# A gated FFN and three further layers with per-sequence LoRA adapters

A Trainium2 kernel in raw Bass, and a series of changes to it. Each change is traced through the code, then its result is given.

The kernel sends 1024 tokens through four residual layers, in token halves of 512 and pairs of 256. In the main products each fp32 operand is split into a high part, written by the scalar engine, and a low part, written by the vector engine, and the tensor engine sums three matmul passes per product in PSUM. A LoRA path first computes a low-rank result into PSUM; the scalar and vector engines scale and split it into `t_rows`, and a second matmul adds it to the layer's group, which in L1 holds nothing else. The engines are ordered by counting semaphores: `low_done`, `t_half_signed` and `t_ready` carry the low-rank results, `group_done` and `x_summed` the finished groups and their sums. `ORDER` and `BANKS` fix the sequence and the PSUM bank of all 32 groups, except that the last group's second pair goes to bank 6, and `bank_free` gives the `x_summed` count at which a bank may be used again.

## The inputs

The reference program's inputs, by name, type and shape:

~~~text
x: float32 [8, 128, 512]
itok_B_2_6: int32 [8]
itok_B_3_7: int32 [8]
itok_B_0_2: int32 [8]
itok_B_6_15: int32 [8]
L0_cond_W_gate: float32 [1376, 512]
L0_cond_W_up: float32 [1376, 512]
L0_cond_W_down: float32 [512, 1376]
L0_cond_A_gate: float32 [1, 16, 16, 512]
L0_cond_B_gate: float32 [1, 16, 1376, 16]
L0_cond_A_up: float32 [1, 16, 16, 512]
L0_cond_B_up: float32 [1, 16, 1376, 16]
L0_cond_A_down: float32 [1, 16, 16, 1376]
L0_cond_B_down: float32 [1, 16, 512, 16]
L1_cond_A: float32 [8, 512, 16]
L1_cond_B: float32 [8, 16, 512]
L2_cond_W: float32 [512, 512]
L2_cond_lora_A: float32 [5, 512, 32]
L2_cond_lora_B_w: float32 [512, 32]
L3_cond_base_weight: float32 [512, 512]
L3_cond_base_bias: float32 [512]
L3_cond_lora_A_w: float32 [32, 16, 512]
L3_cond_lora_B_w: float32 [32, 512, 16]
~~~

## The kernel

This version passes the check below. Parts that the changes do not touch are left out, as marked.

~~~python
from contextlib import ExitStack
import concourse.bass as bass
from concourse import mybir
F32 = mybir.dt.float32
F32R = mybir.dt.float32r
ALU = mybir.AluOpType
ACT = mybir.ActivationFunctionType
DVE_ENGINE = mybir.EngineType.DVE
ACT_ENGINE = mybir.EngineType.Activation
PE_ENGINE = mybir.EngineType.PE
SP_ENGINE = mybir.EngineType.SP
POOL_ENGINE = mybir.EngineType.Pool
P = 128
BATCH, SEQ, HID, FFN = 8, 128, 512, 1376
TOK = BATCH * SEQ
KT = HID // P
FT = -(-FFN // P)
FPAD = FT * P
HALF = TOK // 2
PAIRS = BATCH // 2
PT = 2 * SEQ
RANK = 16
COPIES = 4
DOWN_TILES = KT * FT
PER_CHUNK = 8
CHUNK = PER_CHUNK * P
DOWN_CHUNKS = -(-DOWN_TILES // PER_CHUNK)
CHUNKS = FT + DOWN_CHUNKS
B_BLOCKS = FT + KT // 2
L0_SCALE, L2_SCALE = 0.5, 0.5
ADAPTERS = {"l0": 16, "l1": 8, "l2": 5, "l3": 32}
def lora_chain_kernel(nc, x_t, weights, indices, gu_a, up_b, down_a, l1_b, l1_a, l2_w, l2_a, l2_b,
                      l3_w, l3_a, l3_b, bias, row_signs, out):
    ctx = ExitStack()
    with ctx:
        def sb(name, shape, dt=F32):
            return ctx.enter_context(nc.sbuf_tensor(name, shape, dt))
        def sem(name):
            return ctx.enter_context(nc.semaphore(name))
# ... lines 40 to 46 left out
        def freed(tile, n, h):
            return act_hl[:, tile:tile + n, :, h * HALF:(h + 1) * HALF].rearrange("p a s t -> p (a s) t")
# ... lines 49 to 86 left out
        banks = ctx.enter_context(nc.psum_tensor("banks", [P, 8, 512], F32))
# ... lines 88 to 129 left out
        LATE = {"l1_b": 1, "l1_a": 2, "l2_w": 3, "l2_a": 4, "l2_b": 5, "l3_w": 5 + KT,
                "l3_a": 5 + 2 * KT, "l3_b": 5 + 2 * KT + PAIRS}
        LOW_GATE_UP = range(1, 1 + PAIRS)
        LOW_DOWN = PAIRS + 1
        LOW_L1, LOW_L2, LOW_L3 = [[PAIRS + 2 + n for n in both] for both in ((0, 2), (1, 3), (4, 5))]
        DOWN, L1, L2, L3 = range(4)
        ORDER = [(DOWN, ht, h) for ht in range(KT - 1) for h in range(2)] + [(DOWN, KT - 1, 0)] + \
            [(L1, ht, 0) for ht in range(KT)] + [(DOWN, KT - 1, 1)] + [(L1, ht, 1) for ht in range(KT)] + \
            [(layer, ht, h) for layer in (L2, L3) for h in range(2) for ht in range(KT)]
        BANKS = [0, 1, 2, 3, 4, 0, 1] + [3, 4, 0, 1] + [2] + [4, 0, 1, 2] + [7, 3, 4, 0, 1, 2, 7, 3] + \
            [4, 0, 1, 2, 7, 3, 4, 0]
        PLACE = {g: n for n, g in enumerate(ORDER)}
        GU_A_BY_POOL = 4
        PIECES_BEFORE_A = 7
        LOW_BANK, L2_LOW_BANK = 5, 6
        def count(layer, ht, h):
            return PLACE[(layer, ht, h)] + 1
        def bank(layer, ht, h):
            return banks[:, BANKS[PLACE[(layer, ht, h)]], :]
        def bank_free(layer, ht, h):
            n = PLACE[(layer, ht, h)]
            return max([m + 1 for m in range(n) if BANKS[m] == BANKS[n]], default=0)
        def half_of(h):
            return slice(h * HALF, (h + 1) * HALF)
        def pair_of(pair):
            return slice(pair * PT, (pair + 1) * PT)
        def cols_view(cols):
            v = cols.rearrange("p (b r g) -> p b r g", r=RANK, g=COPIES)
            return v[:, :, :, 0:3], v[:, :, :, 3]
        def gate_up_values(pair):
            return (banks[:, 4 + pair, :].rearrange("p (w t) -> p w t", w=2),
                    t_rows[:, 2 * pair * PT:(2 * pair + 2) * PT].rearrange("p (w t) -> p w t", w=2))
        def l2_t(quarter, h, blk):
            return t_rows[32 * quarter:32 * quarter + 32, half_of(h)].rearrange(
                "p (a t) -> p a t", t=PT)[:, :, blk * SEQ:(blk + 1) * SEQ]
        def l2_low(row, blk):
            return banks[row:row + 32, L2_LOW_BANK, :].rearrange(
                "p (a t) -> p a t", t=PT)[:, :, blk * SEQ:(blk + 1) * SEQ]
        OUT_PARTS = [(ht, half_of(h)) for h in range(2) for ht in range(KT)][:-1] + \
            [(KT - 1, pair_of(pair)) for pair in (PAIRS - 2, PAIRS - 1)]
        FIRST_OUT = count(L3, 0, 0)
        def out_bank(ht, tokens):
            return banks[:, L2_LOW_BANK, :] if (ht, tokens) == OUT_PARTS[-1] else \
                bank(L3, ht, tokens.start // HALF)
        block = ctx.enter_context(nc.Block())
        def load_adapters(eng, engine_type, layer, name):
            at = layer * BATCH
            return nc.values_load_multi_w_load_instructions(
                indices[0:1, at:at + BATCH], engines=[engine_type], min_val=0,
                max_val=ADAPTERS[name] - 1)[1]
        def gather_rows(eng, table, adapter, raw, landed):
            for b in range(BATCH):
                src = table(adapter[b])
                rows = slice(64 * (b % 2), 64 * (b % 2) + 64)
                eng.dma_start(raw[rows, b // 2, :], src.unsqueeze(1).broadcast_to(
                    [RANK, COPIES, src.shape[-1]])).then_inc(landed, 16)
        def gather_cols(table, adapter, raw_of, landed, eng, batches=range(BATCH)):
            for b in batches:
                src = table[bass.ds(adapter[b], 1)]
                src = src.rearrange("a p k r -> (a p) k r") if len(src.shape) == 4 else \
                    src.rearrange("a p c -> (a p) c")
                eng.dma_start(raw_of(b), src).then_inc(landed, 16)
        def gu_a_raw_of(b):
            return gu_a_raw[:, b, :, :, :].rearrange("p w k r -> p (w k r)")
        @block.sync
        def _(sp):
            def x_piece(c):
                h, k = divmod(c, KT)
                sp.dma_start(x_res[:, k, half_of(h)], x_t[k, :, half_of(h)]).then_inc(x_piece_landed[c], 16)
            for k in range(KT):
                sp.dma_start(w_raw[:, 0, k * 256:(k + 1) * 256],
                             weights[0, :, k * 256:(k + 1) * 256]).then_inc(w_piece_landed[k], 16)
                x_piece(k)
            for c in range(KT, KT + 4):
                x_piece(c)
            sp.dma_start(w_raw[:, 1, :], weights[1]).then_inc(w_landed[1], 16)
            l0 = load_adapters(sp, SP_ENGINE, 0, "l0")
            def b_block(n):
                return lambda a: up_b[bass.ds(a, 1), n].rearrange("a r c -> (a r) c")
            for n in range(2):
                gather_rows(sp, b_block(n), l0, b_raw_at[n], b_landed[n])
            sp.wait_ge(piece_ready, KT)
            sp.dma_start(w_raw[:, 0, :], weights[2]).then_inc(w_landed[0], 16)
            with nc.Fori(0, (FT - 1) // 2, engines=[SP_ENGINE]) as i:
                for u in range(2):
                    sp.wait_ge(b_ready, 2 * i + (1 + u))
                    gather_rows(sp, lambda a: up_b[bass.ds(a, 1), bass.ds(2 * i + (2 + u), 1)].rearrange(
                        "a n r c -> (a n r) c"), l0, b_raw_at[u], b_landed[u])
                    sp.wait_ge(w_ready, 2 * i + (1 + u))
                    sp.dma_start(w_raw[:, (1 + u) % 2, :], weights[bass.ds(2 * i + (3 + u), 1)].rearrange(
                        "a p c -> (a p) c")).then_inc(w_landed[(1 + u) % 2], 16)
            sp.wait_ge(b_ready, B_BLOCKS - 2)
            gather_rows(sp, b_block(B_BLOCKS - 1), l0, b_raw_at[0], b_landed[0])
            for n in range(FT + 2, CHUNKS):
                sp.wait_ge(w_ready, n - 2)
                sp.dma_start(w_raw[:, n % 2, :], weights[n]).then_inc(w_landed[n % 2], 16)
                if n == FT + 2:
                    sp.wait_ge(act_ready, 2 * FT)
                    sp.wait_ge(b_ready, B_BLOCKS - 1)
                    sp.dma_start(silu_out[:, :], l2_w).then_inc(late_landed["l2_w"], 16)
                    sp.wait_ge(down_a_ready, FT)
                    sp.dma_start(l2_b_raw, l2_b).then_inc(late_landed["l2_b"], 16)
            sp.wait_ge(w_ready, CHUNKS - 1)
            sp.dma_start(w_raw[:, :, :].rearrange("p a b -> p (a b)"), l3_w).then_inc(
                late_landed["l3_w"], 16)
            for n, (ht, tokens) in enumerate(OUT_PARTS):
                sp.wait_ge(x_summed, FIRST_OUT + n)
                sp.dma_start(out[ht, :, tokens], x_res[:, ht, tokens]).then_inc(out_stored, 16)
            sp.wait_ge(out_stored, 16 * len(OUT_PARTS))
        @block.gpsimd
        def _(pool):
            l0 = load_adapters(pool, POOL_ENGINE, 0, "l0")
            gather_cols(gu_a, l0, gu_a_raw_of, gu_a_landed[0], pool, range(GU_A_BY_POOL))
            pool.dma_start(sign_col[:, :], row_signs).then_inc(signs_landed, 16)
            pool.dma_start(bias_col[:, :], bias).then_inc(bias_landed, 16)
            gather_cols(down_a, l0, lambda b: down_a_raw[:, b, :, :].rearrange(
                "p f r -> p (f r)"), down_a_landed, pool)
            l1 = load_adapters(pool, POOL_ENGINE, 1, "l1")
            pool.wait_ge(gu_a_ready, 1)
            gather_rows(pool, lambda a: l1_a[bass.ds(a, 1)].rearrange("a r o -> (a r) o"), l1, l1_a_raw,
                        late_landed["l1_a"])
            pool.wait_ge(down_a_ready, FT)
            gather_cols(l1_b, l1, lambda b: l1_b_raw[:, b, :, :].rearrange("p k r -> p (k r)"),
                        late_landed["l1_b"], pool)
            l2 = load_adapters(pool, POOL_ENGINE, 2, "l2")
            pool.wait_ge(b_ready, B_BLOCKS)
            gather_cols(l2_a, l2, lambda b: l2_a_raw[:, :, b // 2, 32 * (b % 2):32 * (b % 2) + 32], late_landed["l2_a"], pool)
            l3 = load_adapters(pool, POOL_ENGINE, 3, "l3")
            pool.wait_ge(late_ready, LATE["l1_b"])
            gather_cols(l3_a, l3, lambda b: l3_a_raw[:, b, :, :].rearrange("p k r -> p (k r)"),
                        late_landed["l3_a"], pool)
            pool.wait_ge(late_ready, LATE["l1_a"])
            gather_rows(pool, lambda a: l3_b[bass.ds(a, 1)].rearrange("a r o -> (a r) o"), l3, l3_b_raw,
                        late_landed["l3_b"])
        @block.scalar
        def _(act):
            def hi(dst, src):
                return nc.scalar.activation(dst, src, ACT.Copy)
            def signed(dst, src, sign):
                return nc.scalar.activation(dst, src, ACT.Copy, scale=sign)
            act.wait_ge(scratch_zeroed, 1)
            nc.scalar.activation(scratch[:, :], scratch[:, :], ACT.Silu)
            l0 = load_adapters(act, ACT_ENGINE, 0, "l0")
            for c in range(2 * KT):
# ... lines 274 to 285 left out
                act.wait_ge(x_piece_landed[c], 16)
                hi(x_hl[:, 0, k, half_of(h)], x_res[:, k, half_of(h)]).then_inc(x_piece_hi, 1)
                if c < BATCH - GU_A_BY_POOL:
                    gather_cols(gu_a, l0, gu_a_raw_of, gu_a_landed[1], act, [GU_A_BY_POOL + c])
            act.wait_ge(signs_landed, 16)
            act.wait_ge(sign_scaled, 1)
            def b_block_signed(slot, landed):
                act.wait_ge(b_landed[slot], landed)
                signed(b_rows[:, slot, :, :], b_raw_at[slot], b_sign).then_inc(b_signed, 1)
            def down_a_split(ft, slot):
                his, _ = cols_view(down_a_cols[:, slot, :, :].rearrange("p a c -> p (a c)"))
                hi(his, down_a_raw[:, :, ft, :].unsqueeze(3).broadcast_to(
                    [P, BATCH, RANK, 3])).then_inc(down_a_hi, 1)
            def t_split(row_half, dst, src, sign):
                rows = slice(64 * row_half, 64 * row_half + 64)
                return signed(dst[rows], src[rows], sign[rows])
            def ffn_half(ft, h, step, first):
                act.wait_ge(gate_up_done, step + 1)
                if not first:
                    act.wait_ge(act_ready, step - 1)
                nc.scalar.activation(silu_out[:, half_of(h)], banks[:, 2 * h, :], ACT.Silu).then_inc(
                    silu_done, 1)
            def ffn_hi(ft, h, step):
                act.wait_ge(product_done, step + 1)
                hi(act_hl[:, ft, 0, half_of(h)], silu_out[:, half_of(h)]).then_inc(act_hi, 1)
            def weights_hi(slot, landed):
                act.wait_ge(w_landed[slot], landed)
                hi(w_hl[:, slot, 0, :], w_raw[:, slot, :]).then_inc(w_hi, 1)
# ... lines 314 to 316 left out
            for pair in range(PAIRS):
                act.wait_ge(low_done, LOW_GATE_UP[pair])
                gu_low, gu_t = gate_up_values(pair)
                for r in range(2):
# ... lines 321 to 329 left out
            with nc.Fori(0, (FT - 1) // 2, engines=[ACT_ENGINE]) as i:
                for u in range(2):
                    ft, slot = 2 * i + (1 + u), (1 + u) % 2
                    ft_at = bass.ds(ft, 1)
                    def act_at(h):
                        return act_hl[:, ft_at, 0, half_of(h)].rearrange("p a t -> p (a t)")
                    for h in range(2):
# ... lines 337 to 351 left out
                        act.wait_ge(product_done, step + 1)
                        hi(act_at(h), silu_out[:, half_of(h)]).then_inc(act_hi, 1)
            weights_hi(0, 16 * (FT + 1) // 2)
            act.wait_ge(low_done, LOW_DOWN)
            down_t = t_rows[:, 0:PAIRS * PT].rearrange("p (a t) -> p a t", t=PT)
            for r in range(2):
                at = slice(r * SEQ, (r + 1) * SEQ)
                t_split(r, down_t[:, :, at], banks[:, 4:8, at], t_sign_half).then_inc(t_half_signed, 1)
            def down_chunk_hi(c):
                act.wait_ge(down_chunk_used, c - 1)
                n = FT + c
                slot = n % 2
                act.wait_ge(w_landed[slot], 16 * ((n + 1) // 2))
                m = min(PER_CHUNK, DOWN_TILES - c * PER_CHUNK) * P
                hi(w_hl[:, slot, 0, 0:m], w_raw[:, slot, 0:m]).then_inc(w_hi, 1)
            def x_hi_part(base, ht, h):
                act.wait_ge(x_summed, count(base, ht, h))
                dst = x3_hl if base == L2 else x_hl
                hi(dst[:, 0, ht, half_of(h)], x_res[:, ht, half_of(h)]).then_inc(x_hi, 1)
            def cols_hi(cols, raw):
                his, _ = cols_view(cols)
                return hi(his, raw.unsqueeze(3).broadcast_to([P, BATCH, RANK, 3]))
            def rows_signed(name, rows, raw, gathers):
                act.wait_ge(late_landed[name], 16 * gathers)
                signed(rows, raw, b_sign).then_inc(late_hi, 1)
            def matrix_hi(name, dst, raw):
                act.wait_ge(late_landed[name], 16)
                hi(dst[:, :, 0, :], raw).then_inc(late_hi, 1)
            def low_signed(event, h):
                act.wait_ge(low_done, event)
                dst = t_rows[:, PAIRS * PT + h * HALF:PAIRS * PT + (h + 1) * HALF].rearrange(
                    "p (a t) -> p a t", t=PT)
                src = banks[:, LOW_BANK, :].rearrange("p (a t) -> p a t", t=PT)
                for r in range(2):
                    at = slice(r * SEQ, (r + 1) * SEQ)
                    t_split(r, dst[:, :, at], src[:, :, at], t_sign).then_inc(t_half_signed, 1)
            def l2_low_hi(event, h):
                act.wait_ge(low_done, event)
                for q in (0, 1, 3):
                    for blk in range(2):
                        src = 32 * blk + (64 if q == 3 else 0)
                        last = nc.scalar.activation(l2_t(q, h, blk), l2_low(src, blk), ACT.Copy,
                                                    scale=L2_SCALE)
                last.then_inc(t_half_signed, 2)
# ... lines 396 to 448 left out
        def _(dve):
            def lo(dst, src, hi_part):
                return nc.vector.tensor_tensor(dst, src, hi_part.bitcast(F32), ALU.subtract)
            def add_signed(rows, raw):
                return nc.vector.tensor_tensor(rows, raw, rows.bitcast(F32), ALU.add)
# ... lines 454 to 456 left out
            def cols_lo(cols, raw):
                his, los = cols_view(cols)
                return lo(los, raw, his[:, :, :, 0])
# ... lines 460 to 476 left out
            def b_block_add(n, slot):
                dve.wait_ge(b_signed, n + 1)
                add_signed(b_rows[:, slot, :, :], b_raw_at[slot]).then_inc(b_ready, 1)
            def t_add(rows, dst, src, scale):
                return nc.vector.scalar_tensor_tensor(out=dst[rows], in0=src[rows], scalar=scale,
                                                      in1=dst[rows].bitcast(F32), op0=ALU.mult,
                                                      op1=ALU.add)
            def weights_lo(slot, count, m=CHUNK):
                dve.wait_ge(w_hi, count)
                lo(w_hl[:, slot, 1, 0:m], w_raw[:, slot, 0:m], w_hl[:, slot, 0, 0:m]).then_inc(w_ready, 1)
            weights_lo(1, 1)
            b_block_add(0, 0)
            for pair in range(PAIRS):
                gu_low, gu_t = gate_up_values(pair)
                for r in range(2):
                    at = slice(r * SEQ, (r + 1) * SEQ)
                    dve.wait_ge(t_half_signed, 2 * pair + r + 1)
                    last = t_add(slice(64 * r, 64 * r + 64), gu_t[:, :, at], gu_low[:, :, at], L0_SCALE)
                last.then_inc(t_ready, 1)
            def product(h, step):
                dve.wait_ge(silu_done, step + 1)
                nc.vector.tensor_tensor(silu_out[:, half_of(h)], banks[:, 2 * h + 1, :],
                                        silu_out[:, half_of(h)], ALU.mult).then_inc(product_done, 1)
            for h in range(2):
                product(h, h)
                if h == 1:
                    b_block_add(1, 1)
                    dve.wait_ge(down_a_hi, 1)
                    cols_lo(down_a_cols[:, 0, :, :].rearrange("p a c -> p (a c)"),
                            down_a_raw[:, :, 0, :]).then_inc(down_a_ready, 1)
                dve.wait_ge(act_hi, h + 1)
                lo(act_hl[:, 0, 1, half_of(h)], silu_out[:, half_of(h)],
                   act_hl[:, 0, 0, half_of(h)]).then_inc(act_ready, 1)
            with nc.Fori(0, (FT - 1) // 2, engines=[DVE_ENGINE]) as i:
                for u in range(2):
                    ft, slot = 2 * i + (1 + u), (1 + u) % 2
                    ft_at = bass.ds(ft, 1)
                    for h in range(2):
                        step = 4 * i + (2 + 2 * u + h)
                        dve.wait_ge(silu_done, step + 1)
                        nc.vector.tensor_tensor(silu_out[:, half_of(h)], banks[:, 2 * h + 1, :],
                                                silu_out[:, half_of(h)], ALU.mult).then_inc(
                                                    product_done, 1)
                        if h == 0:
                            dve.wait_ge(w_hi, ft + 1)
                            lo(w_hl[:, 1 - slot, 1, :], w_raw[:, 1 - slot, :],
                               w_hl[:, 1 - slot, 0, :]).then_inc(w_ready, 1)
                        else:
                            dve.wait_ge(b_signed, ft + 2)
                            add_signed(b_rows[:, 1 - slot, :, :], b_raw_at[1 - slot]).then_inc(b_ready, 1)
                            dve.wait_ge(down_a_hi, ft + 1)
                            cols_lo(down_a_cols[:, slot, :, :].rearrange("p a c -> p (a c)"),
                                    down_a_raw[:, :, ft_at, :].rearrange(
                                        "p b f r -> p b (f r)")).then_inc(down_a_ready, 1)
                        dve.wait_ge(act_hi, step + 1)
                        lo(act_hl[:, ft_at, 1, half_of(h)].rearrange("p a t -> p (a t)"),
                           silu_out[:, half_of(h)],
                           act_hl[:, ft_at, 0, half_of(h)].rearrange("p a t -> p (a t)")).then_inc(
                               act_ready, 1)
            weights_lo(0, FT + 1)
            down_t = t_rows[:, 0:PAIRS * PT].rearrange("p (a t) -> p a t", t=PT)
            for r in range(2):
                at = slice(r * SEQ, (r + 1) * SEQ)
                dve.wait_ge(t_half_signed, 2 * (LOW_DOWN - 1) + r + 1)
                last = t_add(slice(64 * r, 64 * r + 64), down_t[:, :, at], banks[:, 4:8, at], L0_SCALE)
            last.then_inc(t_ready, 1)
            def down_chunk_lo(c):
                weights_lo((FT + c) % 2, FT + c, min(PER_CHUNK, DOWN_TILES - c * PER_CHUNK) * P)
            def x_sum(base, ht, h):
                dve.wait_ge(group_done, count(base, ht, h))
                nc.vector.tensor_tensor(x_res[:, ht, half_of(h)], bank(base, ht, h),
                                        x_res[:, ht, half_of(h)], ALU.add).then_inc(x_summed, 1)
            def x_lo_part(base, ht, h):
                dve.wait_ge(x_hi, count(base, ht, h))
                dst = x3_hl if base == L2 else x_hl
                lo(dst[:, 1, ht, half_of(h)], x_res[:, ht, half_of(h)],
                   dst[:, 0, ht, half_of(h)]).then_inc(x_ready, 1)
            def late(name):
                dve.wait_ge(late_hi, LATE[name])
            def x_groups(base, which):
                for i, (ht, h) in enumerate(which):
                    x_sum(base, ht, h)
                    if i:
                        x_lo_part(base, *which[i - 1])
                x_lo_part(base, *which[-1])
# ... lines 562 to 583 left out
            lo(l2_a_cols[:, :, :, 64:128], l2_a_raw, l2_a_cols[:, :, :, 0:64]).then_inc(late_ready, 1)
            def low_add(event, h):
                dst = t_rows[:, PAIRS * PT + h * HALF:PAIRS * PT + (h + 1) * HALF].rearrange(
                    "p (a t) -> p a t", t=PT)
                src = banks[:, LOW_BANK, :].rearrange("p (a t) -> p a t", t=PT)
                for r in range(2):
                    at = slice(r * SEQ, (r + 1) * SEQ)
                    dve.wait_ge(t_half_signed, 2 * (event - 1) + r + 1)
                    last = t_add(slice(64 * r, 64 * r + 64), dst[:, :, at], src[:, :, at], 1.0)
                last.then_inc(t_ready, 1)
            def l2_low_lo(event, h):
                dve.wait_ge(t_half_signed, 2 * event)
                for blk in range(2):
                    last = nc.vector.scalar_tensor_tensor(
                        out=l2_t(2, h, blk), in0=l2_low(32 * blk, blk), scalar=L2_SCALE,
                        in1=l2_t(blk, h, blk).bitcast(F32), op0=ALU.mult, op1=ALU.subtract)
                last.then_inc(t_ready, 1)
            low_add(LOW_L1[0], 0)
            late("l2_b")
            add_signed(l2_b_rows, l2_b_raw).then_inc(late_ready, 1)
            x_groups(L1, [(ht, 0) for ht in range(KT)])
            x_groups(DOWN, [(3, 1)])
            l2_low_lo(LOW_L2[0], 0)
            low_add(LOW_L1[1], 1)
            x_groups(L1, [(ht, 1) for ht in range(KT)])
            for ht in range(KT):
                x_sum(L2, ht, 0)
                dve.wait_ge(late_hi, LATE["l2_b"] + 1 + ht)
                lo(l3_w_hl[:, ht, 1, :], l3_w_raw[:, ht, :], l3_w_hl[:, ht, 0, :]).then_inc(late_ready, 1)
                x_lo_part(L2, ht, 0)
                if ht == 1:
                    l2_low_lo(LOW_L2[1], 1)
            for k in range(KT):
                dve.wait_ge(late_hi, LATE["l3_w"] + 1 + k)
                cols_lo(l3_a_cols[k], l3_a_raw[:, :, k, :]).then_inc(late_ready, 1)
            for ht in range(KT):
                x_sum(L2, ht, 1)
                dve.wait_ge(late_hi, LATE["l3_a"] + 1 + ht)
                add_signed(l3_b_rows[:, ht, :], l3_b_raw[:, ht, :]).then_inc(late_ready, 1)
                if ht == KT - 1:
                    low_add(LOW_L3[0], 0)
                x_lo_part(L2, ht, 1)
            dve.wait_ge(bias_landed, 16)
            for n, (ht, tokens) in enumerate(OUT_PARTS):
                h = tokens.start // HALF
                if (ht, h) == (2, 0):
                    low_add(LOW_L3[1], 1)
                dve.wait_ge(group_done, FIRST_OUT + n)
                nc.vector.scalar_tensor_tensor(
                    out=x_res[:, ht, tokens], in0=out_bank(ht, tokens)[:, 0:tokens.stop - tokens.start],
                    scalar=bias_col[:, ht:ht + 1], in1=x_res[:, ht, tokens],
                    op0=ALU.add, op1=ALU.add).then_inc(x_summed, 1)
        @block.tensor
        def _(pe):
            def passes(dst, w_hi_tile, w_lo_tile, m_hi, m_lo, start, stop=False):
                nc.tensor.matmul(dst, w_hi_tile, m_hi, start=start, stop=False)
                nc.tensor.matmul(dst, w_hi_tile, m_lo, start=False, stop=False)
                return nc.tensor.matmul(dst, w_lo_tile, m_hi, start=False, stop=stop)
            def x_tile(k, h, s, x=x_hl):
                return x[:, s, k, half_of(h)]
            def gate_up_k(slot, k, h):
                for w in range(2):
                    at = slice((2 * k + w) * P, (2 * k + w + 1) * P)
                    passes(banks[:, 2 * h + w, :], w_hl[:, slot, 0, at], w_hl[:, slot, 1, at],
                           x_tile(k, h, 0), x_tile(k, h, 1), k == 0, k == KT - 1)
            def gate_up_low(slot, h):
                for w in range(2):
                    for pair in range(2 * h, 2 * h + 2):
                        c0 = (pair % 2) * PT
                        last = nc.tensor.matmul(banks[:, 2 * h + w, c0:c0 + PT],
                                                b_rows[:, slot, pair, w * P:(w + 1) * P],
                                                t_rows[:, (2 * pair + w) * PT:(2 * pair + w + 1) * PT],
                                                start=False, stop=True, skip_group_check=True)
                last.then_inc(gate_up_done, 1)
            def down_low(act_of, slot):
                for pair in range(PAIRS):
                    for s in range(2):
                        last = nc.tensor.matmul(banks[:, 4 + pair, 0:PT], down_a_cols[:, slot, pair, :],
                                                act_of(s, pair), start=False, stop=True,
                                                skip_group_check=True)
                return last
            def gu_low_cols(h):
                for pair in range(2 * h, 2 * h + 2):
                    for w in range(2):
                        for k in range(KT):
                            for s in range(2):
                                last = nc.tensor.matmul(
                                    banks[:, 4 + pair, w * PT:(w + 1) * PT],
                                    gu_a_cols[:, w, k, pair * P:(pair + 1) * P],
                                    x_hl[:, s, k, pair_of(pair)], start=(k == 0 and s == 0),
                                    stop=(k == KT - 1 and s == 1))
                    last.then_inc(low_done, 1)
            pe.wait_ge(zeros_set, 1)
            for _ in range(18):
                nc.tensor.matmul(banks[:, 7, 0:PT], zeros[:, 0:P], zeros[:, :], start=True, stop=True)
            for c in range(KT + 3):
                pe.wait_ge(piece_ready, c + 1)
                gate_up_k(0, c % KT, c // KT)
            pe.wait_ge(gu_a_ready, 1)
            gu_low_cols(0)
            pe.wait_ge(piece_ready, 2 * KT)
            gu_low_cols(1)
            pe.wait_ge(t_ready, LOW_GATE_UP[PAIRS // 2 - 1])
            pe.wait_ge(b_ready, 1)
            gate_up_low(0, 0)
            for k in range(3, KT):
                gate_up_k(0, k, 1)
            pe.wait_ge(t_ready, LOW_GATE_UP[-1])
            gate_up_low(0, 1)
            for pair in range(PAIRS):
                nc.tensor.matmul(banks[:, 4 + pair, 0:PT], zeros[:, 0:P], zeros[:, :], start=True, stop=True)
            with nc.Fori(0, (FT - 1) // 2, engines=[PE_ENGINE]) as i:
                for u in range(2):
                    ft, slot = 2 * i + (1 + u), (1 + u) % 2
                    pe.wait_ge(w_ready, ft)
                    for h in range(2):
                        pe.wait_ge(product_done, 2 * ft + (h - 1))
                        for k in range(KT):
                            gate_up_k(slot, k, h)
                        if h == 0:
                            pe.wait_ge(b_ready, ft + 1)
                        gate_up_low(slot, h)
                        if h == 0:
# ... lines 707 to 711 left out
            def down_tile(t, halves, freed=None):
                ht, k = divmod(t, FT)
                c, at = divmod(t, PER_CHUNK)
                slot = (FT + c) % 2
                cols = slice(at * P, (at + 1) * P)
                if at == 0:
                    pe.wait_ge(w_ready, FT + c)
                for h in halves:
                    if k == 0 and ht < 2:
                        pe.wait_ge(product_done, 2 * FT - 1 + ht)
                    elif k == 0 and bank_free(DOWN, ht, h):
                        pe.wait_ge(x_summed, bank_free(DOWN, ht, h))
                    last = passes(bank(DOWN, ht, h), w_hl[:, slot, 0, cols], w_hl[:, slot, 1, cols],
                                  act_hl[:, k, 0, half_of(h)], act_hl[:, k, 1, half_of(h)], k == 0,
                                  k == FT - 1)
                if freed is not None:
                    last.then_inc(freed, 1)
            def low_rows(base, ht, h, rows_of, t_base):
                for pair in range(2 * h, 2 * h + 2):
                    c0 = (pair % 2) * PT
                    last = nc.tensor.matmul(bank(base, ht, h)[:, c0:c0 + PT], rows_of(pair),
                                            t_rows[:, t_base + pair * PT:t_base + (pair + 1) * PT],
                                            start=(base == L1 and pair % 2 == 0), stop=True,
                                            skip_group_check=True)
                last.then_inc(group_done, 1)
            def down_rows(ht, h):
                low_rows(DOWN, ht, h, lambda pair: b_rows[
                    :, (FT + ht // 2) % 2, pair, (ht % 2) * P:(ht % 2 + 1) * P], 0)
            for ht in range(KT - 1):
                for k in range(FT):
                    t = ht * FT + k
                    if t == 3:
                        pe.wait_ge(act_ready, 2 * FT)
                        pe.wait_ge(down_a_ready, FT)
                        down_low(lambda s, pair: act_hl[:, FT - 1, s, pair_of(pair)],
                                 (FT - 1) % 2).then_inc(low_done, 1)
                    down_tile(t, range(2), down_chunk_used if t % PER_CHUNK == PER_CHUNK - 1 else None)
                if ht == 0:
                    pe.wait_ge(t_ready, LOW_DOWN)
                    pe.wait_ge(b_ready, FT + 1)
                elif ht == 2:
                    pe.wait_ge(b_ready, B_BLOCKS)
                for h in range(2):
                    down_rows(ht, h)
            def low_cols(cols, h, x):
                for pair in range(2 * h, 2 * h + 2):
                    c0 = (pair % 2) * PT
                    for k in range(KT):
                        for s in range(2):
                            last = nc.tensor.matmul(banks[:, LOW_BANK, c0:c0 + PT],
                                                    cols[k][:, pair * P:(pair + 1) * P],
                                                    x[:, s, k, pair_of(pair)],
                                                    start=(k == 0 and s == 0),
                                                    stop=(k == KT - 1 and s == 1))
                last.then_inc(low_done, 1)
            def l1_groups(h):
                pe.wait_ge(t_ready, LOW_L1[h])
                for ht in range(KT):
                    pe.wait_ge(x_summed, bank_free(L1, ht, h))
                    low_rows(L1, ht, h, lambda pair: l1_a_rows[:, pair, ht * P:(ht + 1) * P], PAIRS * PT)
            for k in range(FT):
                down_tile((KT - 1) * FT + k, [0], act_tile_used)
            down_rows(KT - 1, 0)
            for k in range(FT):
                if k == 4:
                    pe.wait_ge(late_ready, LATE["l1_b"])
                    pe.wait_ge(x_ready, count(DOWN, KT - 1, 0))
                    low_cols(l1_b_cols, 0, x_hl)
                if k == 7:
# ... lines 781 to 784 left out
            def main(base, ht, h, w, x, tiles=range(KT)):
                cols = slice(ht * P, (ht + 1) * P)
                if tiles[0] == 0 and bank_free(base, ht, h):
                    pe.wait_ge(x_summed, bank_free(base, ht, h))
                for k in tiles:
                    passes(bank(base, ht, h), w[:, k, 0, cols], w[:, k, 1, cols],
                           x_tile(k, h, 0, x), x_tile(k, h, 1, x), k == 0, k == KT - 1)
            def l2_low_cols(h, tiles=range(KT)):
                for k in tiles:
                    pe.wait_ge(x_ready, count(L1, k, h))
                    for pair in range(2 * h, 2 * h + 2):
                        for s in range(2):
                            last = nc.tensor.matmul(
                                banks[:, L2_LOW_BANK, (pair % 2) * PT:(pair % 2 + 1) * PT],
                                l2_a_cols[:, k, pair, :], x_hl[:, s, k, pair_of(pair)],
                                start=(k == 0 and pair % 2 == 0 and s == 0), stop=True,
                                skip_group_check=True)
                if k == KT - 1:
                    last.then_inc(low_done, 1)
            def l2_main(ht, h, tiles=range(KT)):
                main(L2, ht, h, l2_w_hl, x_hl, tiles)
            def l2_rows(ht, h):
                pe.wait_ge(t_ready, LOW_L2[h])
                nc.tensor.matmul(bank(L2, ht, h), l2_b_rows[:, ht * P:(ht + 1) * P],
                                 t_rows[:, half_of(h)], start=False, stop=True,
                                 skip_group_check=True).then_inc(group_done, 1)
            def l3_group(ht, h):
                main(L3, ht, h, l3_w_hl, x3_hl)
                pe.wait_ge(late_ready, LATE["l3_b"])
                pe.wait_ge(t_ready, LOW_L3[h])
                low_rows(L3, ht, h, lambda pair: l3_b_rows[:, pair, ht * P:(ht + 1) * P], PAIRS * PT)
            pe.wait_ge(late_ready, LATE["l2_a"])
            for k in range(KT):
                l2_low_cols(0, [k])
                l2_main(0, 0, [k])
                if k == 0:
                    l2_main(1, 0, [k])
            pe.wait_ge(x_ready, count(DOWN, KT - 1, 1))
            low_cols(l1_b_cols, 1, x_hl)
            l2_main(1, 0, range(1, KT))
# ... lines 825 to 834 left out
            l2_main(1, 1)
            l2_rows(0, 1)
            l2_rows(1, 1)
            l2_main(2, 1)
            l2_rows(2, 1)
            l2_main(KT - 1, 1)
            l2_rows(KT - 1, 1)
            pe.wait_ge(late_ready, LATE["l3_a"])
            pe.wait_ge(x_ready, count(L2, KT - 1, 0))
            low_cols(l3_a_cols, 0, x3_hl)
            for ht in range(KT):
                l3_group(ht, 0)
                if ht == 1:
                    pe.wait_ge(x_ready, count(L2, KT - 1, 1))
                    low_cols(l3_a_cols, 1, x3_hl)
            for ht in range(KT - 1):
                l3_group(ht, 1)
            cols = slice((KT - 1) * P, KT * P)
            pe.wait_ge(x_summed, bank_free(L3, KT - 1, 1))
            for pair in (PAIRS - 2, PAIRS - 1):
                dst = out_bank(KT - 1, pair_of(pair))[:, 0:PT]
                for k in range(KT):
                    passes(dst, l3_w_hl[:, k, 0, cols], l3_w_hl[:, k, 1, cols],
                           x3_hl[:, 0, k, pair_of(pair)], x3_hl[:, 1, k, pair_of(pair)], k == 0)
                nc.tensor.matmul(dst, l3_b_rows[:, pair, cols],
                                 t_rows[:, (PAIRS + pair) * PT:(PAIRS + pair + 1) * PT],
                                 start=False, stop=True).then_inc(group_done, 1)
def kernel(**inputs):
    import numpy as np
    import concourse.bacc as bacc
    from concourse.bass_utils import run_bass_kernel_spmd
    a = {k: np.asarray(v) for k, v in inputs.items()}
    def pad_f(m, axis):
        widths = [(0, 0)] * m.ndim
        widths[axis] = (0, FPAD - FFN)
        return np.pad(m, widths)
    def cols_table(t):
        n, r, f = t.shape
        return t.reshape(n, r, f // P, P).transpose(0, 3, 2, 1)
    def gate_up_tiles(w):
        return pad_f(w, 0).reshape(FT, P, KT, P).transpose(0, 3, 2, 1)
    gu = np.stack([gate_up_tiles(a["L0_cond_W_gate"]), gate_up_tiles(a["L0_cond_W_up"])], 3)
# ... lines 877 to 881 left out
    def rows_ffn(t):
        return pad_f(t[0], 1).reshape(-1, FT, P, RANK).transpose(0, 1, 3, 2)
# ... lines 884 to 886 left out
    def square(w):
        return w.T.reshape(KT, P, HID).transpose(1, 0, 2).reshape(P, KT * HID)
# ... lines 889 to 892 left out
    data = {
# ... lines 894 to 905 left out
        "l2_b": np.tile(a["L2_cond_lora_B_w"].T, (COPIES, 1)),
# ... lines 907 to 914 left out
    for name, v in data.items():
        arrays[name] = np.ascontiguousarray(v)
        args.append(nc.dram_tensor(name, v.shape, mybir.dt.from_np(v.dtype), kind="ExternalInput").ap())
    out_t = nc.dram_tensor("out_t", (KT, P, TOK), F32, kind="ExternalOutput").ap()
# ... lines 919 to 923 left out
~~~

## The check

Each version is built for the chip and then run in the instruction-level simulator with its race detector on. The run must end, and the outputs must be finite and agree with the reference within bounds. A version can fail by a data race (a PSUM bank conflict among them), a semaphore race, a deadlock, NaN or inf, wrong values, a read of memory that it has not written, or a refusal by the build. The simulator fills memory that was never written with NaN and refuses most reads of bytes that still belong to an earlier tile.

## Change 1, to the kernel above

~~~diff
--- before.py
+++ after.py
@@ -165,12 +165,6 @@
         def l2_low(row, blk):
             return banks[row:row + 32, L2_LOW_BANK, :].rearrange(
                 "p (a t) -> p a t", t=PT)[:, :, blk * SEQ:(blk + 1) * SEQ]
-        OUT_PARTS = [(ht, half_of(h)) for h in range(2) for ht in range(KT)][:-1] + \
-            [(KT - 1, pair_of(pair)) for pair in (PAIRS - 2, PAIRS - 1)]
-        FIRST_OUT = count(L3, 0, 0)
-        def out_bank(ht, tokens):
-            return banks[:, L2_LOW_BANK, :] if (ht, tokens) == OUT_PARTS[-1] else \
-                bank(L3, ht, tokens.start // HALF)
         block = ctx.enter_context(nc.Block())
         def load_adapters(eng, engine_type, layer, name):
             at = layer * BATCH
@@ -232,10 +226,11 @@
             sp.wait_ge(w_ready, CHUNKS - 1)
             sp.dma_start(w_raw[:, :, :].rearrange("p a b -> p (a b)"), l3_w).then_inc(
                 late_landed["l3_w"], 16)
-            for n, (ht, tokens) in enumerate(OUT_PARTS):
-                sp.wait_ge(x_summed, FIRST_OUT + n)
-                sp.dma_start(out[ht, :, tokens], x_res[:, ht, tokens]).then_inc(out_stored, 16)
-            sp.wait_ge(out_stored, 16 * len(OUT_PARTS))
+            for h in range(2):
+                for ht in range(KT):
+                    sp.wait_ge(x_summed, count(L3, ht, h))
+                    sp.dma_start(out[ht, :, half_of(h)], x_res[:, ht, half_of(h)]).then_inc(out_stored, 16)
+            sp.wait_ge(out_stored, 16 * 2 * KT)
         @block.gpsimd
         def _(pool):
             l0 = load_adapters(pool, POOL_ENGINE, 0, "l0")
@@ -624,15 +619,15 @@
                     low_add(LOW_L3[0], 0)
                 x_lo_part(L2, ht, 1)
             dve.wait_ge(bias_landed, 16)
-            for n, (ht, tokens) in enumerate(OUT_PARTS):
-                h = tokens.start // HALF
-                if (ht, h) == (2, 0):
-                    low_add(LOW_L3[1], 1)
-                dve.wait_ge(group_done, FIRST_OUT + n)
-                nc.vector.scalar_tensor_tensor(
-                    out=x_res[:, ht, tokens], in0=out_bank(ht, tokens)[:, 0:tokens.stop - tokens.start],
-                    scalar=bias_col[:, ht:ht + 1], in1=x_res[:, ht, tokens],
-                    op0=ALU.add, op1=ALU.add).then_inc(x_summed, 1)
+            for h in range(2):
+                for ht in range(KT):
+                    if (ht, h) == (2, 0):
+                        low_add(LOW_L3[1], 1)
+                    dve.wait_ge(group_done, count(L3, ht, h))
+                    nc.vector.scalar_tensor_tensor(
+                        out=x_res[:, ht, half_of(h)], in0=bank(L3, ht, h),
+                        scalar=bias_col[:, ht:ht + 1], in1=x_res[:, ht, half_of(h)],
+                        op0=ALU.add, op1=ALU.add).then_inc(x_summed, 1)
         @block.tensor
         def _(pe):
             def passes(dst, w_hi_tile, w_lo_tile, m_hi, m_lo, start, stop=False):
@@ -847,18 +842,8 @@
                 if ht == 1:
                     pe.wait_ge(x_ready, count(L2, KT - 1, 1))
                     low_cols(l3_a_cols, 1, x3_hl)
-            for ht in range(KT - 1):
+            for ht in range(KT):
                 l3_group(ht, 1)
-            cols = slice((KT - 1) * P, KT * P)
-            pe.wait_ge(x_summed, bank_free(L3, KT - 1, 1))
-            for pair in (PAIRS - 2, PAIRS - 1):
-                dst = out_bank(KT - 1, pair_of(pair))[:, 0:PT]
-                for k in range(KT):
-                    passes(dst, l3_w_hl[:, k, 0, cols], l3_w_hl[:, k, 1, cols],
-                           x3_hl[:, 0, k, pair_of(pair)], x3_hl[:, 1, k, pair_of(pair)], k == 0)
-                nc.tensor.matmul(dst, l3_b_rows[:, pair, cols],
-                                 t_rows[:, (PAIRS + pair) * PT:(PAIRS + pair + 1) * PT],
-                                 start=False, stop=True).then_inc(group_done, 1)
 def kernel(**inputs):
     import numpy as np
     import concourse.bacc as bacc
~~~

The last L3 group, computed and stored as two pair-wide parts in two banks, becomes one full-half `l3_group(KT - 1, 1)`, and `OUT_PARTS`, `FIRST_OUT` and `out_bank` go. Two things are to be checked: whether `group_done` and `x_summed` rise once per L3 group in the order `count(L3, ht, h)` assumes, and whether `main` starts that group only after its bank's previous sum has been read.

Every L3 group now ends in `low_rows`, whose `last.then_inc(group_done, 1)` runs once per call. `ORDER` puts the eight L3 groups at counts 25 to 32, `h` outside and `ht` inside, and the tensor engine calls `l3_group` in that order. The vector loop nests the same way, waits for `count(L3, ht, h)` and adds one to `x_summed` per group. The sync engine awaits the same counts for eight stores and ends at `16 * 2 * KT` = 128. Both semaphores match `count`.

`(L3, KT - 1, 1)` is entry 31 and uses bank 0. The last earlier entry on bank 0 is 25, `(L3, 1, 0)`, so `main` waits for `x_summed` at 26. The vector instruction that reads `bank(L3, 1, 0)` raises that count. The passes then overwrite all 512 columns, and two 256-column row matmuls add to them. The Trainium skill's TensorE page states that matmuls complete in program order, so `group_done` at 32 covers the whole group, and no later matmul writes bank 0.

Verdict: it passes the check.

Result: the version passed the check.

## Change 2, on top of change 1

~~~diff
--- before.py
+++ after.py
@@ -593,13 +593,13 @@
                         out=l2_t(2, h, blk), in0=l2_low(32 * blk, blk), scalar=L2_SCALE,
                         in1=l2_t(blk, h, blk).bitcast(F32), op0=ALU.mult, op1=ALU.subtract)
                 last.then_inc(t_ready, 1)
-            low_add(LOW_L1[0], 0)
+            low_add(4, 0)
             late("l2_b")
             add_signed(l2_b_rows, l2_b_raw).then_inc(late_ready, 1)
             x_groups(L1, [(ht, 0) for ht in range(KT)])
             x_groups(DOWN, [(3, 1)])
-            l2_low_lo(LOW_L2[0], 0)
-            low_add(LOW_L1[1], 1)
+            l2_low_lo(5, 0)
+            low_add(6, 1)
             x_groups(L1, [(ht, 1) for ht in range(KT)])
             for ht in range(KT):
                 x_sum(L2, ht, 0)
@@ -607,7 +607,7 @@
                 lo(l3_w_hl[:, ht, 1, :], l3_w_raw[:, ht, :], l3_w_hl[:, ht, 0, :]).then_inc(late_ready, 1)
                 x_lo_part(L2, ht, 0)
                 if ht == 1:
-                    l2_low_lo(LOW_L2[1], 1)
+                    l2_low_lo(7, 1)
             for k in range(KT):
                 dve.wait_ge(late_hi, LATE["l3_w"] + 1 + k)
                 cols_lo(l3_a_cols[k], l3_a_raw[:, :, k, :]).then_inc(late_ready, 1)
@@ -616,7 +616,7 @@
                 dve.wait_ge(late_hi, LATE["l3_a"] + 1 + ht)
                 add_signed(l3_b_rows[:, ht, :], l3_b_raw[:, ht, :]).then_inc(late_ready, 1)
                 if ht == KT - 1:
-                    low_add(LOW_L3[0], 0)
+                    low_add(8, 0)
                 x_lo_part(L2, ht, 1)
             dve.wait_ge(bias_landed, 16)
             for h in range(2):
~~~

On the vector engine, literal event numbers 4 to 8 replace the `LOW_L1`, `LOW_L2` and `LOW_L3[0]` entries passed to `low_add` and `l2_low_lo`. Two things are to be checked: whether each `t_half_signed` value that `low_add` awaits implies that `low_signed` has written that half of `t_rows`, and whether the value `l2_low_lo` awaits implies that `l2_low_hi` for the same half has finished.

`low_add` waits for `t_half_signed` at `2 * (event - 1) + r + 1`, which for event 4 is 7 and 8. The vector engine has already waited for 9 and 10 through `2 * (LOW_DOWN - 1) + r + 1`, so these waits pass at once. The first L1 half is event 6: `low_cols(l1_b_cols, 0, x_hl)` makes the sixth `low_done` increment, and its signed halves bring 11 and 12.

The first `t_add` can therefore read `LOW_BANK`, bank 5, while the 16 matmuls of `low_cols` write it. Later L1 groups cannot stand in as a signal, because `l1_groups(0)` waits for `t_ready` at 6, which this `low_add` itself raises. The Trainium skill's PSUM page states that the hardware does not arbitrate two engines in one bank and quadrant. `t_rows` need not be signed yet either.

`l2_low_lo(5, 0)` waits for 10, also reached already, while `l2_low_hi` for event 7 brings 14. It is unordered too, but stands behind `low_add(4, 0)` in the vector program, so bank 5 is met first.

Verdict: it fails with a data race.

Result: the version failed with a data race.

~~~text
PsumBankConflict: PSUM bank conflict (core 0): DVE READ(banks) and the earlier PE WRITE(banks) both use PSUM bank 5, partitions 0-31, and nothing orders them: the earlier instruction is PE instruction #1063 and engine DVE is only synchronized with PE instructions through #1047. Two engines may not access one 2048-byte PSUM bank within the same 32-partition quadrant at the same time, reads included and whether or not their bytes overlap (here partitions 0-127 on PE and 0-63 on DVE): the bank is one single-ported RAM per partition and the hardware does not arbitrate. On trn2 the NEFF runs to completion and NRT reports TRAINIUM_NC_ERROR_TYPE_PSUM_COLLISION (NRT_EXEC_COMPLETED_WITH_ERR, code 1004), a colliding read can return corrupted data and a colliding Activation or DVE write is mostly dropped; measured for every pairing of a PE write, an Activation read or write and a DVE read or write in one block, clean across quadrants and across banks. Order the two with a semaphore wait, or put them on different banks. (neuron-cc's scheduler fences such pairs, in a pass concourse does not run; Tile serializes the accesses to each PSUM bank.)
[cut]
~~~

## Change 3, to the kernel above

~~~diff
--- before.py
+++ after.py
@@ -849,10 +849,10 @@
                     low_cols(l3_a_cols, 1, x3_hl)
             for ht in range(KT - 1):
                 l3_group(ht, 1)
+            last_bank = bank(L3, KT - 1, 1)
             cols = slice((KT - 1) * P, KT * P)
-            pe.wait_ge(x_summed, bank_free(L3, KT - 1, 1))
             for pair in (PAIRS - 2, PAIRS - 1):
-                dst = out_bank(KT - 1, pair_of(pair))[:, 0:PT]
+                dst = last_bank[:, (pair % 2) * PT:(pair % 2 + 1) * PT]
                 for k in range(KT):
                     passes(dst, l3_w_hl[:, k, 0, cols], l3_w_hl[:, k, 1, cols],
                            x3_hl[:, 0, k, pair_of(pair)], x3_hl[:, 1, k, pair_of(pair)], k == 0)
~~~

The tensor engine now writes the last group's two pairs into the two column halves of `last_bank`, and its wait on `bank_free(L3, KT - 1, 1)` is removed. Two things are to be checked: whether the first matmul into `last_bank` still follows the last read of that bank's previous group, and whether `out_bank` gives the vector engine the bank and columns each pair was written to.

`bank(L3, KT - 1, 1)` is bank 0, last used by `(L3, 1, 0)`, whose sum makes `x_summed` 26. The half-1 groups before it wait for 25 at most. However, `l3_group(0, 1)` waits for `t_ready` at `LOW_L3[1]` = 11, and that increment sits on the second add of `low_add(LOW_L3[1], 1)`, issued after the sum of `(1, 0)`. The Trainium skill's PSUM page states that VectorE's queue is strict FIFO, so the old group has been read and the first place holds.

`out_bank` is unchanged. For pair 2 it gives bank 0, columns 0 to 255, which are the right ones. The vector engine reads them once `group_done` reaches 25 + 7 = 32, raised by pair 2's row matmul. With no wait, the tensor engine goes on to pair 3: 4 * 3 + 1 = 13 matmuls into columns 256 to 511 of the same bank. Read and writes share the bank in every quadrant with nothing between them, and disjoint columns still collide.

For pair 3 `out_bank` gives bank 6, where the pair was not written. That wrong read waits for 33, so it comes later.

Verdict: it fails with a data race.

Result: the version failed with a data race.

~~~text
PsumBankConflict: PSUM bank conflict (core 0): DVE READ(banks) and the earlier PE WRITE(banks) both use PSUM bank 0, partitions 0-31, and nothing orders them: the earlier instruction is PE instruction #1410 and engine DVE is only synchronized with PE instructions through #1397. Two engines may not access one 2048-byte PSUM bank within the same 32-partition quadrant at the same time, reads included and whether or not their bytes overlap (here partitions 0-127 on PE and 0-127 on DVE): the bank is one single-ported RAM per partition and the hardware does not arbitrate. On trn2 the NEFF runs to completion and NRT reports TRAINIUM_NC_ERROR_TYPE_PSUM_COLLISION (NRT_EXEC_COMPLETED_WITH_ERR, code 1004), a colliding read can return corrupted data and a colliding Activation or DVE write is mostly dropped; measured for every pairing of a PE write, an Activation read or write and a DVE read or write in one block, clean across quadrants and across banks. Order the two with a semaphore wait, or put them on different banks. (neuron-cc's scheduler fences such pairs, in a pass concourse does not run; Tile serializes the accesses to each PSUM bank.)
[cut]
~~~
